# A change to a kernel

A Trainium2 kernel in raw Bass. Each change is traced through the code before it is run; then its result is given, and at the end why.

## The inputs

The reference program's inputs, by name, type and shape:

~~~text
x: float32 [3125, 256]
src: int32 [103125]
dst: int32 [103125]
edge_type_500: int32 [103125]
L0_gnn_mask_embed: float32 [256]
L0_gnn_Wl: float32 [3, 256, 256]
L0_gnn_Wr: float32 [3, 256, 256]
L0_gnn_b: float32 [3, 256]
L0_gnn_gamma: float32 [3, 256]
L0_gnn_beta: float32 [3, 256]
L0_gnn_rmean: float32 [3, 256]
L0_gnn_rvar: float32 [3, 256]
L0_ffn_gate_w: float32 [256, 16]
L0_ffn_gate_b: float32 [16]
L0_ffn_w1: float32 [16, 256, 512]
L0_ffn_b1: float32 [16, 512]
L0_ffn_w2: float32 [16, 512, 256]
L0_ffn_b2: float32 [16, 256]
L0_ffn_gamma: float32 [256]
L0_ffn_beta: float32 [256]
L1_gnn_relation_emb: float32 [500, 256]
L1_gnn_msg_w: float32 [4, 64, 64]
L1_gnn_msg_b: float32 [4, 64]
L1_gnn_upd_w: float32 [4, 64, 64]
L1_gnn_upd_b: float32 [4, 64]
L1_gnn_gate_w: float32 [1, 256]
L1_gnn_gate_b: float32 [1]
L1_ffn_Wr: float32 [256, 8]
L1_ffn_br: float32 [8]
L1_ffn_ln_g: float32 [8, 256]
L1_ffn_ln_b: float32 [8, 256]
L1_ffn_W1: float32 [8, 256, 1024]
L1_ffn_b1: float32 [8, 1024]
L1_ffn_W2: float32 [8, 1024, 256]
L1_ffn_b2: float32 [8, 256]
~~~

## The kernel

This version passes the check below. Parts that the changes do not touch are left out, as marked.

~~~python
from contextlib import ExitStack, contextmanager
import numpy as np
import concourse.bass as bass
from concourse import mybir
ALU = mybir.AluOpType
ACT = mybir.ActivationFunctionType
AX = mybir.AxisListType
F32 = mybir.dt.float32
BF16 = mybir.dt.bfloat16
I32 = mybir.dt.int32
I16 = mybir.dt.int16
U32 = mybir.dt.uint32
P = 128
N, E, D = 3125, 103125, 256
NT = -(-N // P)
TAIL = N - (NT - 1) * P
NP = NT * P
KD = D // P
J = 5
NJ = NT // J
EPS = 1e-5
# ... lines 22 to 31 stand in the diff
STRIPS = -(-N // SW)
GA = 2
GAE = GA * P
GROUPS_A = groups_for(STRIPS, GAE)
CODES = NT * SW
ND = STRIPS * SW
# ... lines 38 to 41 left out
assert GROUPS_A % STREAMS == 0
assert GROUPS_A - E // GAE < GROUPS_A // STREAMS
assert NCH * DC == ND and DC <= 512 and CODES // 2 <= 512 and GROUPS_A <= 512
# ... lines 45 to 50 left out
NTP = 28
# ... lines 52 to 54 left out
assert sum(SHARES) == EDGE_TILES
J2 = 2
W1 = 260
class Steps:
    def __init__(self, engine, sem):
        self.engine, self.sem, self.base, self.n = engine, sem, 0, 0
    def link(self, instruction):
        instruction.then_inc(self.sem, 1)
        self.n += 1
        self.engine.wait_ge(self.sem, self.base + self.n)
        return instruction
    @contextmanager
    def each(self, i, count, steps):
        start, self.base, self.n = self.base + self.n, self.base + self.n + i * steps, 0
        yield
        assert self.n == steps, (self.n, steps)
        self.base, self.n = start + count * steps, 0
class Core:
# ... lines 73 to 76 left out
    def __exit__(self, kind, *_):
        if kind is None and self.sems:
            with self.nc.Block() as block:
                @block.gpsimd
                def _(pool):
                    for sem in self.sems:
                        pool.sem_clear(sem)
        self.ctx.close()
    def sb(self, name, shape, dt=F32):
        return self.ctx.enter_context(self.nc.sbuf_tensor(name, shape, dt))
    def ps(self, name, shape, dt=F32):
        return self.ctx.enter_context(self.nc.psum_tensor(name, shape, dt))
    def sem(self, name):
        self.sems.append(self.ctx.enter_context(self.nc.semaphore(name)))
        return self.sems[-1]
# ... lines 92 to 97 left out
def constants(nc, c):
    c.ident = c.sb("ident", [P, P])
    c.ones = c.sb("ones", [P, P])
    c.before = c.sb("before", [P, P])
    c.iota = c.sb("iota", [P, P])
    c.ident_b = c.sb("ident_b", [P, P], BF16)
    with Core(nc) as k:
        iota_i = k.sb("iota_i", [P, P], I32)
        constants_set(nc, c, iota_i, k.sem("const_set"), k.sem("const_iota"))
def constants_set(nc, c, iota_i, s_set, s_iota):
    with nc.Block() as block:
        @block.gpsimd
        def _(pool):
            pool.memset(c.ident[:, :], 0.0).then_inc(s_set, 1)
            pool.memset(c.ones[:, :], 1.0).then_inc(s_set, 1)
            pool.memset(c.before[:, :], 1.0).then_inc(s_set, 1)
            pool.iota(iota_i[:, :], pattern=[[1, P]], base=0, channel_multiplier=0).then_inc(s_iota, 1)
            pool.wait_ge(s_set, 3)
            pool.affine_select(out=c.ident[:, :], in_=c.ident[:, :], compare_op=ALU.not_equal, fill=1.0,
                               base=0, pattern=[[-1, P]], channel_multiplier=1).then_inc(s_iota, 1)
            pool.affine_select(out=c.before[:, :], in_=c.before[:, :], compare_op=ALU.is_gt, fill=0.0,
                               base=0, pattern=[[1, P]], channel_multiplier=-1)
        @block.vector
        def _(dve):
            dve.wait_ge(s_iota, 1)
            nc.vector.tensor_copy(c.iota[:, :], iota_i[:, :])
            dve.wait_ge(s_iota, 2)
            nc.vector.tensor_copy(c.ident_b[:, :], c.ident[:, :])
def load_rows(dma, sem, dst, dram):
    full = (NT - 1) * P
    dma.dma_start(dst[:, 0:NT - 1, :], dram[0:full, :].rearrange("(t p) d -> p t d", p=P)).then_inc(sem, 16)
    dma.dma_start(dst[0:TAIL, NT - 1, :], dram[full:N, :]).then_inc(sem, 16)
def prepare_edges(nc, c, given, edges, records):
    bits = SW.bit_length() - 1
    by_edge = "(p k) c -> p k c"
    last_row = EDGE_TILES * P
    with Core(nc) as k:
        ed = k.sb("ed", [P, EDGE_TILES + 1, 4], I32)
        ints = k.sb("ed_ints", [P, EDGE_TILES + 1, 4], I32)
# ... lines 137 to 143 stand in the diff
        none = k.sb("none", [P, 8, 4])
        hit_f, run, zeros, pos = (k.sb(x, [P, EDGE_TILES]) for x in ("hit_f", "run", "zeros", "pos"))
        pos_i = k.sb("pos_i", [P, EDGE_TILES], I32)
        first = k.sb("first", [P, STRIPS])
        strip_ends = k.sb("strip_ends", [P, STRIPS])
        SCAT = 8
# ... lines 150 to 152 left out
        before = k.ps("edges_before", [P, 512])
        total = k.ps("edges_total", [P, 512])
        s_edges, s_link, s_rec, s_stored, s_falls, s_fell, s_flag, s_iota, s_count, s_prefix, s_pos, s_order, s_sorted, s_gate = (
            k.sem(f"prep_{x}") for x in ("edges", "link", "rec", "stored", "falls", "fell", "flag", "iota", "count", "prefix",
                                         "pos", "order", "sorted", "gate"))
        s_scat, s_copy = c.pool_sem("prep_scattered"), c.pool_sem("prep_copied")
        with nc.Block() as block:
# ... lines 160 to 172 left out
            def _(pe):
                pe.wait_ge(s_falls, 1)
                nc.tensor.matmul(fell[0:1, 0:1], falls[:, 0:1], c.ones[:, 0:1], start=True, stop=True).then_inc(s_fell, 1)
                pe.wait_ge(s_count, 1)
                nc.tensor.matmul(before[:, 0:STRIPS], c.before[:, :], counts[:, 0:STRIPS], start=True, stop=True)
                nc.tensor.matmul(total[:, 0:STRIPS], c.ones[:, :], counts[:, 0:STRIPS], start=True, stop=True).then_inc(s_prefix, 1)
            @block.vector
            def _(dve):
                v, st = nc.vector, Steps(dve, s_link)
                v.memset(none[:, :, :], -1.0)
                v.memset(rec[:, :, 3], 0.0)
                v.memset(zeros[:, :], 0.0)
                st.link(v.memset(counts[:, :], 0.0))
# ... lines 186 to 198 stand in the diff
                dve.wait_ge(s_prefix, 1)
                st.link(v.tensor_reduce(c.largest[:, :], total[0:1, 0:STRIPS], AX.X, ALU.max))
                with dve.If(unsorted):
                    order = Steps(dve, s_order)
                    order.link(v.tensor_copy(first[:, :], total[:, 0:STRIPS]))
                    order.link(v.tensor_tensor_scan(strip_ends[:, :], first[:, :], zeros[:, 0:STRIPS], 0.0, ALU.add, ALU.add))
                    order.link(v.tensor_tensor(strip_ends[:, :], strip_ends[:, :], first[:, :], ALU.subtract))
                    order.link(v.tensor_tensor(first[:, :], strip_ends[:, :], before[:, 0:STRIPS], ALU.add))
# ... lines 207 to 209 left out
                    order.link(v.tensor_scalar(hit_f[:, :], key[:, 0:EDGE_TILES], float(STRIPS), None, ALU.is_equal))
                    order.link(v.tensor_tensor(pos[:, :], run[:, :], hit_f[:, :], ALU.mult))
                    with dve.Fori(0, STRIPS) as b, order.each(b, STRIPS, 4):
                        order.link(v.tensor_scalar(hit_f[:, :], key[:, 0:EDGE_TILES], c.iota[:, bass.ds(b, 1)], None, ALU.is_equal))
# ... lines 214 to 229 left out
            def _(pool):
                pool.iota(pos_i[:, :], pattern=[[1, EDGE_TILES]], base=0, channel_multiplier=EDGE_TILES).then_inc(s_iota, 1)
# ... lines 232 to 235 left out
                with pool.If(unsorted):
                    pool.wait_ge(s_pos, 1)
                    with pool.Fori(0, EDGE_TILES // SCAT) as i:
# ... lines 239 to 241 left out
                        pool.sem_inc(s_gate, 1)
# ... lines 243 to 246 left out
                        pool.sem_inc(s_gate, 1)
# ... lines 248 to 252 left out
                pool.sem_inc(s_sorted, 1)
        group_tables(nc, c, "ga", counts, STRIPS, GAE, GROUPS_A, c.tab["a_strip"], 1.0, c.tab["a_start"], c.tab["a_col"], SW, 0)
        group_tables(nc, c, "gt", tile_counts, NT, GE, GROUPS, c.tab["g_base"], float(P), c.tab["g_start"], c.tab["g_tile"], 1, 1)
def group_tables(nc, c, name, counts, n, size, groups, class_out, factor, start_out, place_out, step, lag):
    with Core(nc) as k:
# ... lines 258 to 266 left out
        s_link, s_tot, s_c, s_cum, s_u, s_out = (k.sem(f"{name}_{x}") for x in ("link", "tot", "c", "cum", "u", "out"))
        with nc.Block() as block:
            @block.tensor
            def _(pe):
                nc.tensor.matmul(tot[0:n, 0:1], counts[:, 0:n], c.ones[:, 0:1], start=True, stop=True).then_inc(s_tot, 1)
                pe.wait_ge(s_c, 1)
                nc.tensor.matmul(cum[0:n, 0:1], c.before[0:n, 0:n], col[:, 2:3], start=True, stop=True).then_inc(s_cum, 1)
                pe.wait_ge(s_u, 1)
                nc.tensor.matmul(cls[:, 0:groups], c.ones[0:n, :], ended[:, :], start=True, stop=True)
                nc.tensor.matmul(pos[:, 0:groups], less[:, :], ended[:, :], start=True, stop=True).then_inc(s_out, 1)
            @block.vector
            def _(dve):
                v, st = nc.vector, Steps(dve, s_link)
# ... lines 280 to 299 left out
def group_table(v, st, per, per_i, n, size):
    st.link(v.tensor_scalar_add(per[:, 1, 0:n], per[:, 0, 0:n], float(size - 1)))
    st.link(v.tensor_copy(per_i[:, 0, 0:n], per[:, 1, 0:n]))
    bits = size.bit_length() - 1
    st.link(v.tensor_scalar(per_i[:, 1, 0:n], per_i[:, 0, 0:n], bits, bits, ALU.arith_shift_right, ALU.logical_shift_left))
    st.link(v.tensor_copy(per[:, 1, 0:n], per_i[:, 1, 0:n]))
    st.link(v.tensor_tensor(per[:, 4, 0:n], per[:, 0, 0:n], per[:, 1, 0:n], ALU.subtract))
    st.link(v.tensor_scalar_mul(per[:, 1, 0:n], per[:, 1, 0:n], 1.0 / size))
    st.link(v.memset(per[:, 2, 0:n], 0.0))
# ... lines 309 to 315 stand in the diff
        var = k.sb(f"{name}_var", [P, NT])
        tmp = k.sb(f"{name}_tmp", [P, NT])
        s_link, s_var, s_root, s_done, s_store = (k.sem(f"{name}_{x}") for x in ("link", "var", "root", "done", "store"))
        with nc.Block() as block:
            @block.vector
            def _(dve):
                v, st = nc.vector, Steps(dve, s_link)
                with dve.Fori(0, NT) as t:
                    last = v.bn_stats(stats[:, bass.ds(t, 1), :].rearrange("p a s -> p (a s)"),
                                      src[:, bass.ds(t, 1), :].rearrange("p a d -> p (a d)"))
# ... lines 326 to 336 left out
                with dve.Fori(0, NT) as t:
                    v.tensor_scalar(dst[:, bass.ds(t, 1), 0:D].rearrange("p a d -> p (a d)"),
                                    src[:, bass.ds(t, 1), :].rearrange("p a d -> p (a d)"),
                                    mean[:, bass.ds(t, 1)], var[:, bass.ds(t, 1)], ALU.subtract, ALU.mult)
                if after:
                    v.drain().then_inc(s_done, 1)
            @block.scalar
# ... lines 344 to 349 stand in the diff
                    sp.wait_ge(s_done, 2)
                    after(sp, s_store)
def aggregate(nc, c, name, edges, table, width, acc, relation_rows):
    used = D + 1
    with Core(nc) as k:
        ed = k.sb(f"{name}_ed", [P, RING, G, 4], I32)
        dst_f = k.sb(f"{name}_dst_f", [P, RING, G])
        rows = k.sb(f"{name}_rows", [P, RING, G, width])
        rel = k.sb(f"{name}_rel", [P, RING, G, width])
        onehot = k.sb(f"{name}_onehot", [P, RING, G, P])
        sums = k.ps(f"{name}_sums", [P, 2, 512])
        s_edges = [k.sem(f"{name}_edges{s}") for s in range(RING)]
        s_rel = [k.sem(f"{name}_rel{s}") for s in range(RING)]
        s_rows = [c.pool_sem(f"{name}_rows{s}") for s in range(RING)]
        s_link, s_ready, s_sum, s_acc, s_gate = (k.sem(f"{name}_{x}") for x in ("link", "ready", "sum", "acc", "gate"))
        LENT = RING + 1
        with nc.Block() as block:
            @block.sync
            def _(sp):
                with sp.Fori(0, GROUPS // RING) as i:
                    for s in range(RING):
                        start = sp.value_load(c.tab["g_start"][0:1, bass.ds(i * RING + s, 1)], min_val=0, max_val=EDGE_TILES * P)
                        src = edges[bass.ds(start, GE), :].rearrange("(p k) c -> p k c", p=P)
                        rel_src = relation_rows[bass.ds(start, GE), :].rearrange("(p k) c -> p (k c)", p=P)
                        sp.wait_ge(s_sum, i * RING + s + 2)
                        sp.dma_start(ed[:, s, :, :], src).then_inc(s_edges[s], 16)
                        sp.dma_start(rel[:, s, :, :].rearrange("p k c -> p (k c)"), rel_src).then_inc(s_rel[s], 16)
            @block.gpsimd
            def _(pool):
                with pool.Fori(0, GROUPS // RING) as i:
                    for s in range(RING):
                        pool.wait_ge(s_edges[s], i * 16 + 16)
                        pool.sem_inc(s_gate, 1)
                        for g in range(G):
                            pool.indirect_dma_start(rows[:, s, g, :], None, table,
                                                    bass.IndirectOffsetOnAxis(ap=ed[:, s, g, 0:1], axis=0))\
                                .then_inc(s_rows[s], 16)
            @block.vector
            def _(dve):
                v, st = nc.vector, Steps(dve, s_link)
                def add(g, bank, tile):
                    dve.wait_ge(s_acc, g + 1)
                    dve.wait_ge(s_sum, g + LENT)
# ... lines 393 to 395 left out
                with dve.Fori(0, GROUPS // RING) as i, st.each(i, GROUPS // RING, 2 * RING):
                    for s in range(RING):
                        g = i * RING + s
# ... lines 399 to 402 left out
                        for t in range(G):
                            v.tensor_scalar(onehot[:, s, t, :], c.iota[:, 0:P], dst_f[:, s, t:t + 1], None, ALU.is_equal)
                        dve.wait_ge(s_rel[s], i * 16 + 16)
                        dve.wait_ge(s_rows[s], i * (16 * G) + 16 * G)
# ... lines 407 to 411 left out
            def _(pe):
                nc.tensor.matmul(sums[:, 1, 0:used], c.zero_b[:, 0:P], c.zero_b[:, 0:used], start=True, stop=True).then_inc(s_sum, LENT)
                with pe.Fori(0, GROUPS // RING) as i:
                    for s in range(RING):
                        pe.wait_ge(s_ready, i * RING + s + 1)
                        pe.wait_ge(s_acc, i * RING + s + 1)
                        for t in range(G):
                            last = nc.tensor.matmul(sums[:, s % 2, 0:used], onehot[:, s, t, :], rows[:, s, t, 0:used],
                                                    start=t == 0, stop=t == G - 1)
                        last.then_inc(s_sum, 1)
def dense(nc, c, name, sources, M, finish, steps, after=None):
    with Core(nc) as k:
# ... lines 424 to 427 left out
        s_own, s_t, s_turned, s_z, s_free, s_link, s_store = (
            k.sem(f"{name}_{x}") for x in ("own", "t", "turned", "z", "free", "link", "store"))
        with nc.Block() as block:
            @block.scalar
            def _(act):
                with act.Fori(0, NJ) as i:
                    for q, (rows, _, factor) in enumerate(sources):
                        act.wait_ge(s_t, i * n + q + 1)
                        for j in range(J):
                            at = bass.ds(i * J + j, 1)
                            last = nc.scalar.activation(own[q][:, j, :], rows[:, at, 0:D].rearrange("p a d -> p (a d)"), ACT.Copy,
                                                        scale=1.0 if factor is None else factor[:, at])
                        last.then_inc(s_own, 1)
            @block.tensor
            def _(pe):
                pe.sem_inc(s_t, n)
                with pe.Fori(0, NJ) as i:
                    pe.wait_ge(s_free, i + 1)
# ... lines 446 to 460 left out
            def _(dve):
                v, st = nc.vector, Steps(dve, s_link)
                dve.sem_inc(s_free, 1)
                with dve.Fori(0, NJ) as i, st.each(i, NJ, steps):
# ... lines 465 to 470 left out
                    finish(v, st, i * J, z).then_inc(s_free, 1)
                if after:
                    dve.wait_ge(s_free, NJ + 1)
            if after:
                @block.sync
                def _(sp):
                    sp.wait_ge(s_free, NJ + 1)
                    after(sp, s_store)
def load_all(nc, name, loads):
    with Core(nc) as k:
        s = k.sem(f"{name}_loads")
        with nc.Block() as block:
            @block.sync
            def _(sp):
                for out, src in loads:
                    sp.dma_start(out, src, allow_slow_non_contiguous=True).then_inc(s, 16)
                sp.wait_ge(s, 16 * len(loads))
def row(ap):
    return ap.rearrange("(a n) -> a n", a=1).to_broadcast([P, ap.shape[0]])
def split_rows(v, st, dst, src, rest):
    st.link(v.tensor_copy(dst[0], src))
    st.link(v.tensor_tensor(rest, src, dst[0], ALU.subtract))
# ... lines 493 to 519 stand in the diff
                v, st = nc.vector, Steps(dve, s_link)
                for b in range(NTP // T):
                    if b >= 2:
# ... lines 523 to 536 stand in the diff
        rec = k.sb("b_rec", [P, R, GA, 4])
        code = k.sb("b_code", [P, R, GA])
        at = k.sb("b_at", [P, R, GA, P], BF16)
        oh = k.sb("b_oh", [P, R, GA, CODES], BF16)
        numbers = k.sb("b_numbers", [P, CODES], mybir.dt.float16)
        with Core(nc) as kk:
            whole = kk.sb("b_whole", [P, CODES], I32)
            s_n = kk.sem("b_whole_set")
            with nc.Block() as block:
                @block.gpsimd
                def _(pool):
                    pool.iota(whole[:, :], pattern=[[1, CODES]], base=0, channel_multiplier=0).then_inc(s_n, 1)
                @block.vector
# ... lines 550 to 557 stand in the diff
        s_link, s_oh, s_sum, s_m = (k.sem(f"b_{x}") for x in ("link", "onehot", "sum", "m"))
        iota_low = k.sb("b_iota", [P, P], BF16)
        rounds = GROUPS_A // R
        with nc.Block() as block:
            @block.sync
            def _(sp):
                with sp.Fori(0, rounds) as i:
# ... lines 565 to 579 stand in the diff
                        for t in range(GA):
                            v.tensor_scalar(at[:, s, t, :], iota_low[:, :], rec[:, s, t, 0:1], None, ALU.is_equal)
                        dve.wait_ge(s_link, st.base + st.n)
                        for t in range(GA):
                            last = v.tensor_scalar(oh[:, s, t, :], numbers[:, :], code[:, s, t:t + 1], None, ALU.is_equal)
                        last.then_inc(s_oh, 1)
            @block.tensor
            def _(pe):
                pe.sem_inc(s_sum, R)
                with pe.Fori(0, rounds) as i:
                    for s in range(R):
                        col = pe.value_load(c.tab["a_col"][0:1, bass.ds(i + s * rounds, 1)], min_val=0, max_val=MW - SW)
                        pe.wait_ge(s_m, i * R + s + 1)
# ... lines 593 to 599 stand in the diff
                                                        oh[:, s, t, t0 * SW:t1 * SW], start=False, stop=t == GA - 1)
                        last.then_inc(s_sum, 1)
            @block.scalar
            def _(act):
                act.sem_inc(s_m, R)
                with act.Fori(0, rounds) as i:
                    for s in range(R):
                        col = act.value_load(c.tab["a_col"][0:1, bass.ds(i + s * rounds, 1)], min_val=0, max_val=MW - SW)
                        act.wait_ge(s_sum, i * R + s + 1 + R)
# ... lines 609 to 613 left out
            def _(pool):
                relation_work(pool)
def node_degrees(nc, c, m):
    with Core(nc) as k:
        clip = k.sb("nd_clip", [P, NTP])
# ... lines 619 to 623 left out
        with nc.Block() as block:
            @block.tensor
            def _(pe):
                pe.wait_ge(s_ones, 1)
                for t in range(NT):
                    w = min(P, MW - t * P)
                    for q in range(NT):
                        last = nc.tensor.matmul(cols[0:w, t:t + 1], m[:, q, t * P:t * P + w], ones[:, :], start=q == 0, stop=q == NT - 1)
                last.then_inc(s_in, 1)
                pe.wait_ge(s_over, 1)
                nc.tensor.matmul(number[0:1, 0:1], over[:, :], c.ones[:, 0:1], start=True, stop=True).then_inc(s_over, 1)
            @block.vector
            def _(dve):
# ... lines 637 to 645 left out
                v.tensor_reduce(most[:, :], c.deg[:, 1, :], AX.X, ALU.max)
                v.tensor_scalar_max(clip[:, :], c.deg[:, 1, :], 1.0)
                v.tensor_scalar(wide[:, :], c.largest[:, :], float(LARGEST), None, ALU.is_gt).then_inc(s_deg, 1)
                dve.wait_ge(s_deg, 3)
                v.tensor_scalar(over[:, :], most[:, :], 255.5, None, ALU.is_gt).then_inc(s_over, 1)
# ... lines 651 to 655 left out
def gnn0_layer(nc, c, I, layer, m, h_table, h_next, parts, next_parts, x_dram, out_table, r_table, relation_rows):
    final = out_table is not None
    with Core(nc) as k:
        n = f"l{layer}"
        wl, wr, shift = k.sb(f"{n}_wl", [P, KD, D]), k.sb(f"{n}_wr", [P, KD, D]), k.sb(f"{n}_shift", [P, D])
        with Core(nc) as kk:
# ... lines 662 to 666 left out
            s_link, s_var, s_root = (kk.sem(f"{n}_bn_{x}") for x in ("link", "var", "root"))
# ... lines 668 to 681 left out
                def _(act):
                    act.wait_ge(s_var, 1)
                    nc.scalar.activation(shift[:, :], vecs[:, 4, :], ACT.Sqrt).then_inc(s_root, 1)
        U = 5
        part = k.sb(f"{n}_part", [P, U, 3, D], BF16)
# ... lines 687 to 696 left out
        s_part = [k.sem(f"{n}_part{u}") for u in range(U)]
        s_h = [k.sem(f"{n}_hrow{s}") for s in range(2)]
        (s_mm, s_sum, s_evac_a, s_evac_v, s_turn, s_hT, s_aT, s_z, s_zused, s_new, s_save, s_saved, s_link, s_deg) = (
            k.sem(f"{n}_{x}") for x in ("mm", "sum", "evac_a", "evac_v", "turn", "hT", "aT", "z", "zused", "new", "save",
# ... lines 701 to 705 left out
        with nc.Block() as block:
            @block.sync
            def _(sp):
# ... lines 709 to 714 left out
                def save(b, t0, s):
# ... lines 716 to 718 left out
                    sp.dma_start(out, h[:, s, :, :]).then_inc(s_save, 16)
                    if not final:
                        sp.dma_start(ahead, nxt[:, :, :, :].rearrange("p j q d -> p j (q d)")).then_inc(s_save, 16)
                    sp.wait_ge(s_save, b * (16 * stores) + 16 * stores)
                    sp.sem_inc(s_saved, 1)
                b0 = t0 = 0
                for p, (_, _, tiles) in enumerate(PORTIONS):
                    with sp.Fori(0, NT // U) as i:
                        for u in range(U):
                            src = parts[bass.ds(i * U + u, 1), :, :].rearrange("a p f -> p (a f)")
                            sp.wait_ge(s_mm, i * U + u + p * NT + 1)
                            sp.dma_start(part[:, u, :, :].rearrange("p q d -> p (q d)"), src).then_inc(s_part[u], 16)
# ... lines 731 to 743 left out
            def _(pe):
                pe.sem_inc(s_mm, U)
                b0 = 0
                for p, (col0, widths, _) in enumerate(PORTIONS):
# ... lines 748 to 753 left out
                    with pe.Fori(0, NT // U) as i:
                        for u in range(U):
                            pe.wait_ge(s_part[u], i * 16 + p * (NT // U) * 16 + 16)
# ... lines 757 to 769 left out
                    last.then_inc(s_sum, 1)
# ... lines 771 to 795 left out
            def _(act):
                act.sem_inc(s_z, 1)
                if layer == 0:
                    junk = aggT[:, 0, 0:MW // 2].bitcast(BF16)
                    for q in range(NT):
                        nc.scalar.activation(junk, m[:, q, :], ACT.Copy, accum_out=c.deg[:, 0, q:q + 1]).then_inc(s_deg, 1)
                        act.wait_ge(s_deg, q + 1)
                b0 = 0
                for p, (_, widths, _) in enumerate(PORTIONS):
                    act.wait_ge(s_sum, p + 1)
# ... lines 806 to 821 left out
            def _(dve):
                v, st = nc.vector, Steps(dve, s_link)
                dve.sem_inc(s_zused, 2)
                dve.sem_inc(s_saved, 1)
                dve.sem_inc(s_new, 1)
                b0 = t0 = 0
                for p, (_, widths, tiles) in enumerate(PORTIONS):
                    nb = len(widths)
                    dve.wait_ge(s_sum, p + 1)
# ... lines 831 to 859 left out
            def _(pool):
                relation_work(pool)
def relation_tables(nc, c, I, r_table):
    with Core(nc) as m:
# ... lines 864 to 868 left out
        s_l, s_link, s_a, s_b, s_r, s_st = (m.sem(f"rel_{x}") for x in ("load", "link", "a", "b", "done", "st"))
        last_rel = RELATIONS - (RT - 1) * P
        with nc.Block() as block:
            @block.sync
            def _(sp):
                src = I["L1_gnn_relation_emb"]
                sp.wait_ge(s_a, 1)
                sp.dma_start(raw[:, 0:RT - 1, :], src[0:(RT - 1) * P, :].rearrange("(t p) d -> p t d", p=P)).then_inc(s_l, 16)
                sp.dma_start(raw[0:last_rel, RT - 1, :], src[(RT - 1) * P:RELATIONS, :]).then_inc(s_l, 16)
                sp.dma_start(gw[:, :], row(I["L1_gnn_gate_w"].rearrange("a n -> (a n)"))).then_inc(s_l, 16)
                sp.dma_start(gb[:, :], row(I["L1_gnn_gate_b"])).then_inc(s_l, 16)
# ... lines 880 to 883 left out
            def _(dve):
# ... lines 885 to 891 left out
                st.link(v.tensor_reduce(gate[:, :], prod[:, :, :], AX.X, ALU.add))
# ... lines 893 to 897 left out
            def _(act):
                act.wait_ge(s_a, 2)
                nc.scalar.activation(gate[:, :], gate[:, :], ACT.Sigmoid).then_inc(s_b, 1)
class RelationRows:
    def __init__(self, nc, c, k, name, r_table, out, first, tiles, size):
        self.nc, self.c, self.table, self.out, self.first, self.size = nc, c, r_table, out, first, size
        self.chunks = tiles // size
        assert self.chunks % 4 == 0 and tiles % size == 0
# ... lines 906 to 910 left out
    def __call__(self, pool):
        size = self.size
        out = self.out[0:EDGE_TILES * P, :].rearrange("(p k) c -> p k c", p=P)
        def gather(chunk, s):
            pool.tensor_copy(self.kind[:, s, :], self.c.kinds[:, bass.ds(chunk * size + self.first, size)]).then_inc(self.s_kind, 1)
            pool.wait_ge(self.s_kind, chunk + 1)
            pool.sem_inc(self.s_gate, 1)
# ... lines 918 to 920 left out
        def store(chunk, s, uses):
            pool.wait_ge(self.s_row[s], uses * (16 * size))
            pool.sem_inc(self.s_gate, 1)
# ... lines 924 to 931 left out
        with pool.Fori(1, self.chunks // 4 - 1) as i:
            for s in range(4):
                store(i * 4 + s, s, i + 1)
                pool.wait_ge(self.s_out[(s + 2) % 4], i * 16 + (0 if s < 2 else 16))
                pool.sem_inc(self.s_gate, 1)
                gather(i * 4 + (s + 2), (s + 2) % 4)
        last = self.chunks - 4
        for s in range(4):
            store(last + s, s, self.chunks // 4)
            if s < 2:
                pool.wait_ge(self.s_out[s + 2], 16 * (self.chunks // 4 - 1))
                gather(last + s + 2, s + 2)
        for s in range(4):
            pool.wait_ge(self.s_out[s], 16 * (self.chunks // 4))
def gnn0(nc, c, I, edges, r_table, relation_rows):
# ... lines 947 to 955 stand in the diff
            c.tab["a_col"] = kk.sb("a_col", [1, GROUPS_A], I32)
            s_t = kk.sem("a_tables")
            with nc.Block() as block:
                @block.sync
                def _(sp):
                    for t, d in ((c.tab["a_strip"], c.tab["a_strip_d"]), (c.tab["a_start"], c.tab["a_start_d"]), (c.tab["a_col"], c.tab["a_col_d"])):
                        sp.dma_start(t[:, :], d).then_inc(s_t, 16)
                    sp.wait_ge(s_t, 48)
# ... lines 964 to 966 left out
        for layer in range(3):
            gnn0_layer(nc, c, I, layer, m, h_tables[min(layer, 1)], h_tables[1], parts[layer % 2], parts[1 - layer % 2], I["x"], x1 if layer == 2 else None,
                       r_table, relation_rows)
    return x1, h_tables
def crowded_gnn0(nc, c, I, edges, h_tables, x1):
    with Core(nc) as k:
# ... lines 973 to 976 left out
        part = k.sb("w_part", [P, 2, EDGE_TILES])
        ed, dst_f = k.sb("w_ed", [P, G, 4], I32), k.sb("w_dst", [P, G])
        onehot, rows = k.sb("w_onehot", [P, G, P]), k.sb("w_rows", [P, G, D + 1])
# ... lines 980 to 985 left out
        (s_start, s_ed, s_w, s_link, s_oh, s_sum, s_added, s_own, s_turn, s_turned, s_z, s_tile, s_saved, s_var, s_root,
# ... lines 987 to 991 left out
        with nc.Block() as block:
            @block.sync
            def _(sp):
                crowded = sp.value_load(c.flags[0:1, 1:2], min_val=0, max_val=1)
                with sp.If(crowded):
                    sp.dma_start(h[:, :, :], h_tables[0][0:NP, :].rearrange(by_tile, p=P)).then_inc(s_start, 16)
                    sp.dma_start(x[:, :, :], I["x"][0:NP, :].rearrange(by_tile, p=P)).then_inc(s_start, 16)
                    sp.dma_start(every[:, :, :], edges[0:EDGE_TILES * P, :].rearrange("(p k) c -> p k c", p=P)).then_inc(s_start, 16)
                    for layer in range(3):
                        with sp.Fori(0, GROUPS) as g:
                            start = sp.value_load(c.tab["g_start"][0:1, bass.ds(g, 1)], min_val=0, max_val=EDGE_TILES * P)
                            src = edges[bass.ds(start, GE), :].rearrange("(p k) c -> p k c", p=P)
                            sp.wait_ge(s_added, g + layer * GROUPS + 1)
                            sp.dma_start(ed[:, :, :], src).then_inc(s_ed, 16)
                        if layer:
                            sp.wait_ge(s_tile, layer * NT)
                        loads = [(wl[:, :, :], I["L0_gnn_Wl"][layer].rearrange("(k p) n -> p k n", p=P)),
                                 (wr[:, :, :], I["L0_gnn_Wr"][layer].rearrange("(k p) n -> p k n", p=P)),
                                 *[(vecs[:, q, :], row(I[f"L0_gnn_{v}"][layer])) for q, v in enumerate(("b", "gamma", "beta", "rmean", "rvar"))]]
                        for out, src in loads:
                            sp.dma_start(out, src, allow_slow_non_contiguous=True).then_inc(s_w, 16)
                        sp.wait_ge(s_tile, (layer + 1) * NT)
                        table = x1 if layer == 2 else h_tables[1]
                        sp.dma_start(table[0:NP, :].rearrange(by_tile, p=P), h[:, :, :]).then_inc(s_saved, 16)
                        sp.wait_ge(s_saved, 16 * (layer + 1))
                        sp.sem_inc(s_table, 1)
            @block.gpsimd
            def _(pool):
                crowded = pool.value_load(c.flags[0:1, 1:2], min_val=0, max_val=1)
                with pool.If(crowded):
                    for layer in range(3):
                        if layer:
                            pool.wait_ge(s_table, layer)
                        with pool.Fori(0, GROUPS) as g:
                            pool.wait_ge(s_ed, g * 16 + layer * GROUPS * 16 + 16)
                            pool.sem_inc(s_one, 1)
# ... lines 1028 to 1031 left out
            def _(dve):
                v, st = nc.vector, Steps(dve, s_link)
                crowded = dve.value_load(c.flags[0:1, 1:2], min_val=0, max_val=1)
                with dve.If(crowded):
# ... lines 1036 to 1040 left out
                    with dve.Fori(0, EDGE_TILES) as e:
                        dve.wait_ge(s_used, e + 1)
                        v.tensor_scalar(low[:, :], c.iota[:, 0:P], part[:, 0, bass.ds(e, 1)], None, ALU.is_equal)
                        v.tensor_scalar(tile_of[:, :], c.iota[:, 0:NT], part[:, 1, bass.ds(e, 1)], None, ALU.is_equal).then_inc(s_cnt, 1)
                    dve.wait_ge(s_used, EDGE_TILES + 2)
                    v.tensor_copy(c.deg[:, 0, 0:NT], counted[:, 0:NT])
                    dve.sem_inc(s_added, 1)
                    for layer in range(3):
                        st.link(v.memset(acc[:, :, :], 0.0))
                        with dve.Fori(0, GROUPS) as g, st.each(g, GROUPS, 2):
# ... lines 1051 to 1056 left out
                            last.then_inc(s_oh, 1)
                            dve.wait_ge(s_sum, g + layer * GROUPS + 1)
# ... lines 1059 to 1089 left out
            def _(pe):
                crowded = pe.value_load(c.flags[0:1, 1:2], min_val=0, max_val=1)
                with pe.If(crowded):
# ... lines 1093 to 1097 left out
                    for layer in range(3):
                        with pe.Fori(0, GROUPS) as g:
                            pe.wait_ge(s_oh, g + layer * GROUPS + 1)
                            pe.wait_ge(s_rows, g * (16 * G) + layer * GROUPS * 16 * G + 16 * G)
                            for t in range(G):
                                last = nc.tensor.matmul(sums[:, 0:D + 1], onehot[:, t, :], rows[:, t, :], start=t == 0, stop=t == G - 1)
                            last.then_inc(s_sum, 1)
# ... lines 1105 to 1118 left out
            def _(act):
                crowded = act.value_load(c.flags[0:1, 1:2], min_val=0, max_val=1)
                with act.If(crowded):
                    for layer in range(3):
                        act.wait_ge(s_var, layer + 1)
                        nc.scalar.activation(shift[:, :], vecs[:, 4, :], ACT.Sqrt).then_inc(s_root, 1)
# ... lines 1125 to 1145 left out
def route(nc, c, name, ne, tiles, softmax_first, logits, weight, slot, e_tab, xn, xs):
    with Core(nc) as k:
# ... lines 1148 to 1163 left out
        s_link, s_a, s_b, s_m, s_rank, s_slot, s_z, s_zd = (
            k.sem(f"{name}_r{x}") for x in ("link", "to_act", "to_dve", "both", "rank", "slot", "zero", "zeroed"))
# ... lines 1166 to 1226 left out
            def _(act):
                act.wait_ge(s_a, 1)
                if softmax_first:
                    nc.scalar.activation(logits[:, :, :], logits[:, :, :], ACT.Exp).then_inc(s_b, 1)
                else:
                    nc.scalar.activation(small[:, 1, :], small[:, 0, :], ACT.Exp).then_inc(s_b, 1)
            @block.tensor
            def _(pe):
                pe.wait_ge(s_m, 1)
                flat = both[:, :, :].rearrange("p t e -> p (t e)")
                nc.tensor.matmul(rank[:, 0:NT * ne], c.before[:, :], flat, start=True, stop=True)
                nc.tensor.matmul(total[:, 0:NT * ne], c.ones[:, :], flat, start=True, stop=True).then_inc(s_rank, 1)
            @block.sync
            def _(sp):
                sp.wait_ge(s_z, 1)
                view = xs.rearrange("(p a) d -> p (a d)", p=P)
                n, at = rows_total // P, 0
                for at in range(0, n, 2048):
                    w = min(2048, n - at)
                    sp.dma_start(view[:, at:at + w], zero[:, 0:w]).then_inc(s_zd, 16)
            @block.gpsimd
            def _(pool):
                pool.wait_ge(s_zd, 16 * -(-(rows_total // P) // 2048))
                pool.wait_ge(s_slot, 1)
                for t in range(NT):
                    n = P if t < NT - 1 else TAIL
                    for q in range(2):
                        pool.indirect_dma_start(xs, bass.IndirectOffsetOnAxis(ap=slot[0:n, q, t:t + 1], axis=0),
                                                xn[0:n, t, :], None).then_inc(s_sc, 16)
                pool.wait_ge(s_sc, 16 * 2 * NT)
def run_experts(nc, c, name, ne, nf, FC, tiles, xs, ys, e_tab, w1, b1, w2, b2, norm, act_fn):
    with Core(nc) as k:
# ... lines 1259 to 1276 left out
        s_x = [k.sem(f"{name}_x{s}") for s in range(2)]
# ... lines 1278 to 1282 left out
        with nc.Block() as block:
            @block.sync
            def _(sp):
                sp.dma_start(xb[:, 0, :], xs[0:P, :]).then_inc(s_x[0], 16)
                with sp.Fori(0, tiles // 2) as i:
                    for s in range(2):
# ... lines 1289 to 1296 left out
                        sp.dma_start(xb[:, 1 - s, :], ax).then_inc(s_x[1 - s], 16)
# ... lines 1298 to 1300 left out
            def _(pe):
                def turn(t, s, u):
                    pe.wait_ge(s_x[s], u * 16)
# ... lines 1304 to 1322 left out
                pe.sem_inc(s_xt, 1)
                pe.sem_inc(s_h, 2 * HB)
                pe.sem_inc(s_y, 2)
# ... lines 1326 to 1341 left out
            def _(act):
                with act.Fori(0, tiles // 2) as i:
                    for s in range(2):
# ... lines 1345 to 1347 left out
                        for h in range(KD):
                            src = pX[s][:, h * P:(h + 1) * P]
# ... lines 1350 to 1361 left out
            def _(dve):
                dve.sem_inc(s_yb, 2)
# ... lines 1364 to 1372 left out
            def _(pool):
                pool.sem_inc(s_yfree, 2)
                with pool.Fori(0, tiles // 2) as i:
                    for s in range(2):
                        t = 2 * i + s
                        pool.wait_ge(s_yb, t + 3)
                        pool.sem_inc(s_gate, 1)
                        pool.dma_start(ys[bass.ds(t * P, P), :], yb[:, s, :]).then_inc(s_st[s], 16)
                        pool.wait_ge(s_st[s], i * 16 + 16)
                        pool.sem_inc(s_yfree, 1)
# ... lines 1383 to 1388 left out
            def _(pool):
                for q in range(2):
                    for t in range(NT):
                        n = P if t < NT - 1 else TAIL
                        pool.indirect_dma_start(got[0:n, q, t, :], None, ys,
                                                bass.IndirectOffsetOnAxis(ap=slot[0:n, q, t:t + 1], axis=0)).then_inc(s_got, 16)
# ... lines 1395 to 1421 left out
            def _(sp):
                for bo in range(4):
                    for bi in range(4):
                        at = (bi % 2) * C
                        sp.dma_start(raw[at:at + C, bi // 2, bo, :], w[abs(table[bo][bi])]).then_inc(s_l, 16)
                sp.dma_start(raw_b[:, :], row(bias)).then_inc(s_l, 16)
# ... lines 1428 to 1441 left out
def gnn1(nc, c, I, edges, relation_rows):
    h_table = c.dram("h1_table", [NP, W1])
    with Core(nc) as k:
        h = k.sb("h1", [P, NT, D])
        layernorm(nc, c, "ln1", c.x, h)
        with Core(nc) as m:
# ... lines 1448 to 1450 left out
            with nc.Block() as block:
                @block.sync
                def _(sp):
                    sp.wait_ge(s_h, 2)
                    sp.dma_start(h_table.rearrange("(t p) d -> p t d", p=P), out[:, :, :]).then_inc(s_st, 16)
                    sp.wait_ge(s_st, 16)
                @block.scalar
                def _(act):
                    act.wait_ge(s_clip, 1)
                    nc.scalar.activation(clip[:, :, :], clip[:, :, :], ACT.Sqrt).then_inc(s_root, 1)
# ... lines 1461 to 1482 left out
            def _(dve):
                nc.vector.tensor_tensor(weighted[:, :], acc[:, 0:NT, D], c.norm_dst[:, :], ALU.mult)
# ... lines 1485 to 1499 left out
def build(nc, I, out):
    with Core(nc) as c:
# ... lines 1502 to 1521 left out
        with Core(nc) as k:
# ... lines 1523 to 1528 left out
            with nc.Block() as block:
                @block.vector
                def _(dve):
                    nc.vector.memset(none[:, :, :], 0.0).then_inc(s_none, 1)
                    nc.vector.memset(c.zero_b[:, :], 0.0)
                    dve.wait_ge(s_wide, 1)
                    nc.vector.tensor_copy(c.wide_iota[:, :], wide_i[:, :])
                @block.gpsimd
                def _(pool):
                    pool.iota(wide_i[:, :], pattern=[[1, GROUPS_A]], base=0, channel_multiplier=0).then_inc(s_wide, 1)
                    pool.memset(c.alive[:, :], 1.0).then_inc(s_al, 1)
                    pool.wait_ge(s_al, 1)
                    pool.affine_select(out=c.alive[:, :], in_=c.alive[:, :], compare_op=ALU.is_gt, fill=0.0,
                                       base=TAIL, pattern=[[0, 1]], channel_multiplier=-1)
                @block.sync
                def _(sp):
                    sp.wait_ge(s_none, 1)
                    sp.dma_start(relation_rows[EDGE_TILES * P:EDGE_ROWS, :].rearrange("(p k) c -> p k c", p=P), none[:, :, :])\
                        .then_inc(s_tail, 16)
                    sp.wait_ge(s_tail, 16)
# ... lines 1549 to 1552 left out
                def _(sp):
                    for name in tables:
                        sp.dma_start(c.tab[name + "_d"], c.tab[name][:, :]).then_inc(s_tab, 16)
                    sp.wait_ge(s_tab, 16 * len(tables))
        x1, h_tables = gnn0(nc, c, I, edges, r_table, relation_rows)
# ... lines 1558 to 1563 left out
        def norm_and_add(y):
            with Core(nc) as m:
# ... lines 1566 to 1568 left out
                s_link = m.sem("ffn0_link")
                with nc.Block() as block:
                    @block.vector
                    def _(dve):
                        v, st = nc.vector, Steps(dve, s_link)
                        wide = [P, NT, D]
                        st.link(v.tensor_tensor(y[:, :, :], y[:, :, :], bc(g[:, :].unsqueeze(1), wide), ALU.mult))
                        st.link(v.tensor_tensor(y[:, :, :], y[:, :, :], bc(b[:, :].unsqueeze(1), wide), ALU.add))
                        v.tensor_tensor(c.x[:, :, :], c.x[:, :, :], y[:, :, :], ALU.add)
# ... lines 1578 to 1585 left out
                    def _(sp):
                        full = (NT - 1) * P
                        sp.dma_start(out[0:full, :].rearrange("(t p) d -> p t d", p=P), y[:, 0:NT - 1, :]).then_inc(s_out, 16)
                        sp.dma_start(out[full:N, :], y[0:TAIL, NT - 1, :]).then_inc(s_out, 16)
                        sp.wait_ge(s_out, 32)
# ... lines 1591 to 1618 left out
~~~

## The check

Each version is built for the chip and then run in the instruction-level simulator with its race detector on. The run must end, and the outputs must be finite and agree with the reference within bounds. A version can fail by a data race, a semaphore race, a deadlock, NaN or inf, wrong values, a read of memory that it has not written, or a refusal by the build. The simulator fills memory that was never written with NaN and refuses most reads of bytes that still belong to an earlier tile.

## Change 1, to the kernel above

~~~diff
--- before.py
+++ after.py
@@ -22,10 +22,10 @@
 EDGE_TILES = -(-E // (4 * P)) * 4
 EDGE_ROWS = EDGE_TILES * P + 1024
 NOWHERE = 1 << 20
-RING = 4
+RING = 8
 def groups_for(classes, size):
     return -(-((E + classes * (size - 1)) // size) // RING) * RING
-G = 4
+G = 2
 GE = G * P
 GROUPS = groups_for(NT, GE)
 SW = 32
@@ -137,7 +137,9 @@
         rec = k.sb("rec", [P, EDGE_TILES, 4])
         low = k.sb("low", [P, EDGE_TILES])
         key = k.sb("key", [P, EDGE_TILES + 1], BF16)
-        hit = k.sb("hit", [P, EDGE_TILES], BF16)
+        HITS = 7
+        assert STRIPS % HITS == 0
+        hit = k.sb("hit", [P, HITS, EDGE_TILES], BF16)
         falls = k.sb("falls", [P, 1])
         counts = k.sb("counts", [P, NT * P // SW])
         tile_counts = k.sb("tile_counts", [P, NT])
@@ -186,13 +188,15 @@
                 dve.wait_ge(s_edges, 48)
                 st.link(v.tensor_scalar(ints[:, :, 2], ed[:, :, 1], bits, None, ALU.arith_shift_right))
                 st.link(v.tensor_scalar_min(key[:, :], ints[:, :, 2], float(STRIPS)))
-                st.link(v.tensor_tensor(hit[:, :], key[:, 0:EDGE_TILES], key[:, 1:EDGE_TILES + 1], ALU.is_gt))
-                v.tensor_reduce(falls[:, :], hit[:, :], AX.X, ALU.add).then_inc(s_falls, 1)
+                st.link(v.tensor_tensor(hit[:, 0, :], key[:, 0:EDGE_TILES], key[:, 1:EDGE_TILES + 1], ALU.is_gt))
+                v.tensor_reduce(falls[:, :], hit[:, 0, :], AX.X, ALU.add).then_inc(s_falls, 1)
                 dve.wait_ge(s_fell, 1)
                 v.tensor_scalar_min(c.flags[:, 0:1], fell[0:1, 0:1], 1.0).then_inc(s_flag, 1)
-                with dve.Fori(0, STRIPS) as b, st.each(b, STRIPS, 1):
-                    st.link(v.tensor_scalar(hit[:, :], key[:, 0:EDGE_TILES], c.iota[:, bass.ds(b, 1)], 0.0, ALU.is_equal, ALU.add,
-                                            accum_out=counts[:, bass.ds(b, 1)]))
+                with dve.Fori(0, STRIPS // HITS) as b, st.each(b, STRIPS // HITS, 1):
+                    for q in range(HITS):
+                        last = v.tensor_scalar(hit[:, q, :], key[:, 0:EDGE_TILES], c.iota[:, bass.ds(b * HITS + q, 1)], 0.0,
+                                               ALU.is_equal, ALU.add, accum_out=counts[:, bass.ds(b * HITS + q, 1)])
+                    st.link(last)
                 v.tensor_reduce(tile_counts[:, :], counts[:, :].rearrange("p (t s) -> p t s", t=NT), AX.X, ALU.add).then_inc(s_count, 1)
                 dve.wait_ge(s_flag, 1)
                 unsorted = dve.value_load(c.flags[0:1, 0:1], min_val=0, max_val=1)
@@ -309,7 +313,7 @@
     st.link(v.tensor_tensor_scan(per[:, 3, 0:n], per[:, 1, 0:n], per[:, 2, 0:n], 0.0, ALU.add, ALU.add))
     st.link(v.tensor_tensor(per[:, 5, 0:n], per[:, 3, 0:n], per[:, 1, 0:n], ALU.subtract))
     st.link(v.tensor_scalar_mul(per[:, 5, 0:n], per[:, 5, 0:n], float(size)))
-def layernorm(nc, c, name, src, dst, after=None, NT=NT):
+def layernorm(nc, c, name, src, dst, after=None, NT=NT, beside=None):
     with Core(nc) as k:
         stats = k.sb(f"{name}_stats", [P, NT, 6])
         mean = k.sb(f"{name}_mean", [P, NT])
@@ -344,6 +348,10 @@
             def _(act):
                 act.wait_ge(s_var, 1)
                 nc.scalar.activation(tmp[:, :], var[:, :], ACT.Sqrt).then_inc(s_root, 1)
+            if beside:
+                @block.gpsimd
+                def _(pool):
+                    beside(pool)
             if after:
                 @block.sync
                 def _(sp):
@@ -493,27 +501,25 @@
     st.link(v.tensor_copy(dst[1], rest))
     st.link(v.tensor_tensor(rest, rest, dst[1], ALU.subtract))
     return v.tensor_copy(dst[2], rest)
-def gnn0_start(nc, c, I, x_dram, h_table, parts):
-    with Core(nc) as k:
-        x = k.sb("x0", [P, NTP, D])
-        s_x = k.sem("x0_load")
-        with nc.Block() as block:
-            @block.sync
-            def _(sp):
-                sp.dma_start(x[:, :, :], x_dram.rearrange("(t p) d -> p t d", p=P)).then_inc(s_x, 16)
-                sp.wait_ge(s_x, 16)
+def gnn0_start(nc, c, I, x_dram, h_table, parts, m):
+    with Core(nc) as k:
         h = k.sb("h0", [P, NTP, D])
         s_mask = k.sem("mask_row")
+        load_all(nc, "x0", [(h[:, :, :], x_dram.rearrange("(t p) d -> p t d", p=P))])
         def mask_row(sp, s_store):
             sp.dma_start(h[0:1, 0, :], I["L0_gnn_mask_embed"].rearrange("(a n) -> a n", a=1)).then_inc(s_mask, 16)
             sp.wait_ge(s_mask, 16)
             sp.dma_start(h_table.rearrange("(t p) d -> p t d", p=P), h[:, :, :]).then_inc(s_store, 16)
             sp.wait_ge(s_store, 16)
-        layernorm(nc, c, "ln0", x, h, mask_row, NTP)
-        T = 4
+        def zero_matrix(pool):
+            for t in range(NT):
+                pool.memset(m[:, t, :], 0.0)
+        layernorm(nc, c, "ln0", h, h, mask_row, NTP, zero_matrix)
+        T = 2
         part = k.sb("part0", [P, 2, T, 3, D], BF16)
         rest = k.sb("rest0", [P, T, D])
-        s_link, s_part, s_save, s_free = (k.sem(f"split_{x}") for x in ("link", "part", "save", "free"))
+        s_link, s_part, s_free = (k.sem(f"split_{x}") for x in ("link", "part", "free"))
+        s_save = [k.sem(f"split_save{q}") for q in range(2)]
         with nc.Block() as block:
             @block.vector
             def _(dve):
@@ -523,14 +529,18 @@
                         dve.wait_ge(s_free, b - 1)
                     split_rows(v, st, [part[:, b % 2, :, q, :] for q in range(3)], h[:, b * T:b * T + T, :], rest[:, :, :])\
                         .then_inc(s_part, 1)
+                    dve.wait_ge(s_part, b + 1)
             @block.sync
             def _(sp):
                 for b in range(NTP // T):
                     sp.wait_ge(s_part, b + 1)
                     sp.dma_start(parts[b * T:b * T + T].rearrange("t p f -> p t f"),
-                                 part[:, b % 2, :, :, :].rearrange("p t q d -> p t (q d)")).then_inc(s_save, 16)
-                    sp.wait_ge(s_save, 16 * b + 16)
-                    sp.sem_inc(s_free, 1)
+                                 part[:, b % 2, :, :, :].rearrange("p t q d -> p t (q d)")).then_inc(s_save[b % 2], 16)
+                    if b >= 1:
+                        sp.wait_ge(s_save[(b - 1) % 2], (b + 1) // 2 * 16)
+                        sp.sem_inc(s_free, 1)
+                last = NTP // T - 1
+                sp.wait_ge(s_save[last % 2], (last // 2 + 1) * 16)
 def build_matrix(nc, c, records, m, relation_work):
     with Core(nc) as k:
         R = STREAMS
@@ -550,8 +560,6 @@
                 def _(dve):
                     dve.wait_ge(s_n, 1)
                     nc.vector.tensor_scalar_add(numbers[:, :], whole[:, :], 1.0)
-                    for t in range(NT):
-                        nc.vector.memset(m[:, t, :], 0.0)
         halves = ((0, NT // 2 + 1), (NT // 2 + 1, NT))
         strips = k.ps("b_strips", [P, 2 * R, 512])
         s_rec = [k.sem(f"b_rec{s}") for s in range(R)]
@@ -565,15 +573,17 @@
                     for s in range(R):
                         start = sp.value_load(c.tab["a_start"][0:1, bass.ds(i + s * rounds, 1)], min_val=0, max_val=EDGE_TILES * P)
                         src = records[bass.ds(start, GAE), :].rearrange("(p k) c -> p k c", p=P)
-                        sp.wait_ge(s_sum, i * R + s + 1)
+                        sp.wait_ge(s_oh, i * R + s + 1)
                         sp.dma_start(rec[:, s, :, :], src).then_inc(s_rec[s], 16)
             @block.vector
             def _(dve):
                 v, st = nc.vector, Steps(dve, s_link)
                 st.link(v.tensor_copy(iota_low[:, :], c.iota[:, :]))
+                dve.sem_inc(s_oh, R)
                 with dve.Fori(0, rounds) as i, st.each(i, rounds, R):
                     for s in range(R):
                         dve.wait_ge(s_rec[s], i * 16 + 16)
+                        dve.wait_ge(s_sum, i * R + s + 1)
                         v.scalar_tensor_tensor(code[:, s, :], rec[:, s, :, 2], c.tab["a_strip"][:, bass.ds(i + s * rounds, 1)],
                                                rec[:, s, :, 1], ALU.is_equal, ALU.mult).then_inc(s_link, 1)
                         st.n += 1
@@ -593,7 +603,7 @@
                         for b, (t0, t1) in enumerate(halves):
                             nc.tensor.matmul(strips[:, 2 * s + b, 0:(t1 - t0) * SW], c.ident_b[:, :], m[:, t0:t1, bass.ds(col, SW)],
                                              start=True, stop=False)
-                        pe.wait_ge(s_oh, i * R + s + 1)
+                        pe.wait_ge(s_oh, i * R + s + 1 + R)
                         for t in range(GA):
                             for b, (t0, t1) in enumerate(halves):
                                 last = nc.tensor.matmul(strips[:, 2 * s + b, 0:(t1 - t0) * SW], at[:, s, t, :],
@@ -947,9 +957,9 @@
     h_tables = [c.dram(f"h_table{q}", [NTP * P, D]) for q in range(2)]
     x1 = c.dram("x1", [NTP * P, D])
     parts = [c.dram(f"parts{q}", [NTP, P, 3 * D], BF16) for q in range(2)]
-    gnn0_start(nc, c, I, I["x"], h_tables[0], parts[0])
     with Core(nc) as k:
         m = k.sb("matrix", [P, NT, MW], BF16)
+        gnn0_start(nc, c, I, I["x"], h_tables[0], parts[0], m)
         with Core(nc) as kk:
             c.tab["a_strip"] = kk.sb("a_strip", [P, GROUPS_A])
             c.tab["a_start"] = kk.sb("a_start", [1, GROUPS_A], I32)
~~~

### Trace

1. The diff, hunk by hunk.
- Constants: `RING` 4→8, `G` 4→2. `GE`, `GROUPS`, `GROUPS_A` follow, as do the slots and semaphores of `aggregate`.
- `hit` becomes `[P, HITS, EDGE_TILES]`, `HITS = 7`.
- The counting loop does seven strips a trip with one link. `falls` reads `hit[:, 0, :]`.
- `layernorm` gets `beside`, run in a gpsimd body.
- `gnn0_start` takes `m`, loads x into `h`, normalises in place, zeroes `m` on gpsimd, `T` 4→2, `s_save` becomes a pair, and DVE waits on `s_part`.
- `build_matrix` loses the `m` memsets. `rec` reuse goes by `s_oh`, seeded with R. DVE waits on `s_sum`, and PE waits R higher.
- `gnn0` calls `gnn0_start` inside the scope of `m`.

2. Constants. NT = 25, STRIPS = 98, EDGE_TILES = 808. `GROUPS` = (103125 + 25*255)//256 = 427, rounded to 432 (before: 226→228). `GROUPS_A` = (103125 + 98*255)//256 = 500, rounded to 504. Does 504 break an assert? `STREAMS` is left out, but `strips` takes 2*R banks, and the Trainium skill (PSUM) gives 8, so R ≤ 4. 504 divides by 1 to 4. For R = 4, 504 - 402 = 102 < 126. 504 ≤ 512 holds, and `cls[:, 0:groups]` with 432 fits one bank. `wide_iota` has 504 columns, which covers 432. These close.

3. Bounds of group reads. `start` is at most 103424. Adding 256 gives 103680, below EDGE_ROWS = 103424 + 1024. `bits = size.bit_length() - 1` is 8 for 256. In bounds.

4. `aggregate` with RING = 8, LENT = 9. Slot reload: `sp.wait_ge(s_sum, i * RING + s + 2)`. After group j, `s_sum` is 9 + j + 1. Group 8 (i=1, s=0) waits 10, which is group 0 done. Group 200 waits 202, which is group 192 done. Group 431 waits 433, group 423 done. Exactly the previous user of each slot.
The gathers wait `s_edges[s]` at i*16+16, so `rows` is free as well. With G = 2 the wait is `i * (16 * G) + 16 * G`: 32 on trip 0 and 1728 on trip 53, matching two gathers of 16. One group per slot semaphore is in flight, as the Trainium skill (DMA) asks.
`sums[:, s % 2]` alternates across trips because 8 is even. RING*G stays 16, so buffers keep their size.

5. Semaphore count in `aggregate`: 24 slot semaphores plus 5, against 12 plus 5. Are the 256 on the core, of which some are reserved, in danger? The body of `pool_sem` is left out. The printed scopes each hold a few dozen at most, so twelve more looks harmless, though it is not provable here.

6. Crowded path: `s_rows` ends at 3*432*32 = 41472, where the old constants gave 3*228*64 = 43776. Lower, so no new ceiling is approached.

7. Counting loop. 98 = 14*7. Trip 0 writes columns 0..6, trip 7 columns 49..55, trip 13 columns 91..97. The six unlinked instructions write distinct `hit[:, q, :]` and distinct columns of `counts`, and read `key` and `c.iota`, both settled. Can trip b+1 overwrite `hit[:, 0, :]` in flight? `st.link(last)` waits on the last of a strict FIFO engine. `st.each(b, 14, 1)` sees n = 1, base + b. First trip: `hit[:, 0, :]` is read by the `falls` reduce, and `dve.wait_ge(s_fell, 1)` follows the PE matmul that waited on `s_falls`. Ordered.
`counts` was zeroed under a link. The reduce to `tile_counts` comes after the last link. Columns 98, 99 remain zero. Dtypes of `accum_out` are unchanged. `hit` grows by 6*1616 = 9696 bytes in a scope whose visible tiles come to some tens of KiB; no strain is evident.

8. In-place layernorm. The load into `h` ends with `sp.wait_ge(s, 16 * len(loads))` before the layernorm block. Statistics of all 28 tiles are read in the first `Fori`; the second writes `h[:, t, :]` from the same addresses. Could the split ports of VectorE's 2×_2P mode spoil this? The Trainium skill warns of partial overlap between output and input. Here every element maps onto itself, so port 1 overwrites only what it has read. The middle lines 326 to 336 are left out, but they compute `mean` and `var`, which the second loop needs after all statistics.
The mask row is written after `sp.wait_ge(s_done, 2)`, then awaited, then `h_table` is stored and awaited. No reader of the unnormalised x remains: `split_rows` reads `h`, as before.

9. Zeroing `m`. Twenty-five `pool.memset(m[:, t, :], 0.0)` in SBUF, legal for GpSimd. They touch all of `m` before build_matrix's PE read. They carry no semaphore; what orders them? The layernorm `Block` ends, then the split block, the table loading block, and the `build_matrix` blocks follow. The last `affine_select` in `constants_set` is ordered in just this manner, also across engines, so the block boundary is what the code relies on. `m` is allocated before the call and shares no bytes with `h`. The removed memsets had no wait of their own: `s_n` still orders `numbers`. The write therefore precedes the first read.

10. Split loop, 28/2 = 14 trips. DVE at b = 2 waits `s_free` 1, given by sync trip 1 after save 0. At b = 7 it waits 6, given by trip 6 after save 5, the last user of slot 1. At b = 13 it waits 12, after save 11. Sync at b = 1 waits `s_save[0]` 16. At b = 7, `s_save[0]` 64, saves 0, 2, 4, 6. At b = 13, `s_save[0]` 112, seven saves. The tail waits `s_save[1]` (6+1)*16 = 112. Does another save share a semaphore in flight? At trip b only saves b-1 and b are out, of different parity. Clean.
`rest` is read by the final copy, and `dve.wait_ge(s_part, b + 1)` holds the next trip.

11. `build_matrix`, R = 4 assumed for numbers. `s_oh` begins at 4, and after group j is 5 + j. SP for group 4 waits 5: group 0's last one-hot, later on the same FIFO engine than the reads of `rec` for `code` and `at`. DVE group 4 waits `s_sum` 5 = 4 + 1, PE done with group 0, so `at` and `oh` slot 0 are free. PE group 0 waits `s_oh` 5, which only the real one-hot reaches beyond the seed. The last group, 503, waits 508 = 4 + 504. `s_rec[s]`: the next DMA goes out only after DVE has passed its wait for the former one.
Could it cycle? SP g needs DVE g-4; DVE g needs SP g and PE g-4; PE g needs DVE g and ACT g-4. All backward edges point to earlier groups, and the seeds open groups 0 to 3. `code` reuse is covered by the same `s_sum` wait. The unseeded startup is fine: `st.link` needs only the copy before `dve.sem_inc(s_oh, R)`.

12. Space at the new peak. MW is left out; with MW = 3136, `m` is 25*3136*2 = 156800 bytes. `h` 28672, `part` 6144, `rest` 2048: together 193664. Usable is about 208 KiB, leaving about 19,200 for persistent constants. Visible ones, taken as if all were live here: five matrices 2304, `wide_iota` 2016, g tables up to 3*1728 = 5184, `kinds` presumably 3232, `zero_b` taken as about 520: near 13.3 KiB. It fits by this estimate, but shapes are partly left out, so the total cannot be formed. `c.x` (25600) would break it if allocated this early; the layers also need `wl`, `wr`, `part`, `aggT` beside `m`, which speaks for room of this order.

13. Weighing. No ordering, count or bound fails. The riskiest new access is the unsignalled GpSimd zeroing of `m`, closed by the end of the layernorm `Block` before `build_matrix`. The remaining risk is SBUF space with `h0` beside `m`, then padding groups in left-out tables. The forecast is that the version passes.

Verdict before the run: it passes the check (chance of passing: 82 in 100).

### Result

The version passed the check.

## Why change 1 passed

A near version failed with a semaphore race:

~~~text
SemaphoreRace: SP (I-1004) waits for semaphore $150 split_save >= 16, which can be met by SP (I-1000) (incremented it to 16) and also by SP (I-1002) (incremented it to 32): on hardware the wait may pass after either.
~~~

From that version to this one:

~~~diff
--- before.py
+++ after.py
@@ -519,5 +519,6 @@
         part = k.sb("part0", [P, 2, T, 3, D], BF16)
         rest = k.sb("rest0", [P, T, D])
-        s_link, s_part, s_save, s_free = (k.sem(f"split_{x}") for x in ("link", "part", "save", "free"))
+        s_link, s_part, s_free = (k.sem(f"split_{x}") for x in ("link", "part", "free"))
+        s_save = [k.sem(f"split_save{q}") for q in range(2)]
         with nc.Block() as block:
             @block.vector
@@ -535,9 +536,10 @@
                     sp.wait_ge(s_part, b + 1)
                     sp.dma_start(parts[b * T:b * T + T].rearrange("t p f -> p t f"),
-                                 part[:, b % 2, :, :, :].rearrange("p t q d -> p t (q d)")).then_inc(s_save, 16)
+                                 part[:, b % 2, :, :, :].rearrange("p t q d -> p t (q d)")).then_inc(s_save[b % 2], 16)
                     if b >= 1:
-                        sp.wait_ge(s_save, 16 * b)
+                        sp.wait_ge(s_save[(b - 1) % 2], (b + 1) // 2 * 16)
                         sp.sem_inc(s_free, 1)
-                sp.wait_ge(s_save, 16 * (NTP // T))
+                last = NTP // T - 1
+                sp.wait_ge(s_save[last % 2], (last // 2 + 1) * 16)
 def build_matrix(nc, c, records, m, relation_work):
     with Core(nc) as k:
~~~

The easiest place to break is the split store loop, which now lets a second store start before the first is awaited. Trip `b` issues its store on `s_save[b % 2]`, then waits `s_save[(b - 1) % 2]` for `(b + 1) // 2 * 16`. At b = 1 that is 16 on `s_save[0]`, which only store 0 raises. At b = 13 it is 112, the seven even stores. Store `b` shares its semaphore with store `b - 2`, which trip `b - 1` has already awaited. So each wait can be met in only one way, and `sp.sem_inc(s_free, 1)` truly says that the `part` slot is free.

The near version put all stores on one `s_save` and waited `16 * b`. At b = 1 stores 0 and 1 are both in flight. The message says so: the wait for 16 "can be met by SP (I-1000)" and "also by SP (I-1002)". These are likely stores 0 and 1. The deciding rule, in the message and in the Trainium skill's page on DMA bandwidth and descriptors, is that increments of two DMAs in flight on one semaphore can mix to fill a count meant for the first alone. The kernel before the change also used one `s_save`, but waited `16 * b + 16` straight after each store, so only one was ever outstanding.

On a chip. No chip run of this version is shown, and a pass in the simulator leaves that open.

The trace in hindsight. The forecast was right. Step 10 decided it: it counted both parities, asked whether two stores in flight share a semaphore, and closed that by "of different parity". Its values 16, 64, 112 and the tail's 112 recount correctly.

One false figure is in step 12: "near 13.3 KiB". The listed 2304, 2016, 5184, 3232 and 520 sum to 13256 bytes, or 12.9 KiB.

Step 12 also rested on a guessed MW and a presumed `kinds`, step 11 on an assumed R = 4, and step 5 on the unprinted `pool_sem`. The pass settles that SBUF space and the semaphore supply suffice, and that the checker accepts zeroing `m` on GpSimd ahead of later blocks.

To carry over. When a store loop is changed to wait for the previous DMA after issuing the next, check that the two DMAs in flight increment different semaphores, and recount each wait as the number of stores on that semaphore alone.
